# A change to a kernel

A Trainium2 kernel in raw Bass. Each change is traced through the code before it is run; then its result is given, and at the end why.

## The inputs

From the reference program:

~~~python
kernel_name = 'mk_gnn_resnorm_d2_gnn_r8_7307f8'
~~~

The reference program's inputs, by name, type and shape:

~~~text
x: float32 [12500, 160]
src: int32 [200000]
dst: int32 [200000]
edge_attr_16: float32 [200000, 16]
edge_attr_4: float32 [200000, 4]
node_vec1: float32 [12500, 1]
L0_gnn_gamma_s: float32 [64]
L0_gnn_beta_s: float32 [64]
L0_gnn_gamma_v: float32 [32]
L0_gnn_Ws_src: float32 [64, 64]
L0_gnn_Wv_src: float32 [32, 32]
L0_gnn_Ws_dst: float32 [64, 64]
L0_gnn_Wv_dst: float32 [32, 32]
L0_gnn_W_rbf: float32 [16, 224]
L0_gnn_W_alpha: float32 [96, 64]
L0_gnn_alpha_dot: float32 [1, 4, 16]
L0_gnn_Ws_val: float32 [96, 64]
L0_gnn_Wv_val: float32 [128, 32]
L0_gnn_Wg: float32 [64, 32]
L0_gnn_w2_ss: float32 [64]
L0_gnn_w2_sv: float32 [64]
L0_gnn_w2_vs: float32 [32]
L0_gnn_w2_vv0: float32 [32]
L0_gnn_w2_vv1: float32 [32]
L0_gnn_Ws_vlin: float32 [96, 64]
L0_gnn_Wv_vlin: float32 [128, 32]
L0_gnn_Wps: float32 [64, 64]
L0_gnn_Wpv: float32 [32, 32]
L1_gnn_Wfc1: float32 [16, 64]
L1_gnn_Wfc2: float32 [64, 192]
L1_gnn_Wsc0: float32 [64, 64]
L1_gnn_Wsc1: float32 [32, 32]
L1_gnn_Wl1_0: float32 [64, 64]
L1_gnn_Wl1_1: float32 [32, 32]
L1_gnn_Wl2_s: float32 [96, 64]
L1_gnn_Wl2_v: float32 [96, 32]
L1_gnn_Wa: float32 [96, 1]
~~~

## The kernel

This version passes the check below. Parts that the changes do not touch are left out, as marked.

~~~python
import math
from contextlib import ExitStack
import numpy as np
import concourse.bass as bass
from concourse import mybir
P = 128
TILES = 4
GROUP = TILES * P
RING = 4
CS, CV = 64, 32
D = CS + 3 * CV
HEADS, AS, AV = 4, 16, 8
# ... lines 13 to 17 left out
SEG_TILES = 16
# ... lines 19 to 35 left out
def wait(engine, sem, value):
    if not isinstance(value, int) or value > 0:
# ... lines 38 to 80 left out
    first = sb("first", [P, chunks], I32)
# ... lines 82 to 158 left out
def split_weight(nc, dve, whole, rest, parts, parted):
    take = lambda k, source: nc.vector.tensor_copy(parts[:, k, :], source).then_inc(parted, 1)
    leave = lambda k, source: nc.vector.tensor_tensor(rest, source, parts[:, k, :], ALU.subtract).then_inc(parted, 1)
# ... lines 162 to 170 left out
def load_basis(engine, into, basis_d, at, sem):
    row = 0
    for parts in PARTS_OF_PAIRS:
        rows = 16 * parts
        engine.dma_start(into[row:row + rows, :], basis_d[0:rows, bass.ds(at, GROUP)]).then_inc(sem, 16)
        row += rows
def stack_weight(engine, parts, stacked, sem):
    n = parts.shape[0]
    for g, (_, part) in enumerate(PAIRS):
        engine.dma_start(stacked[g * n:(g + 1) * n, :], parts[:, part, :]).then_inc(sem, 16)
# ... lines 181 to 194 left out
def prepare(nc, rbf_d, basis_d, xn, table_src, table_dst, w, ident, issued):
# ... lines 196 to 202 left out
    with ExitStack() as ctx:
# ... lines 204 to 208 left out
        part = sb("part", [P, 2, 3, size], BF16)
# ... lines 210 to 244 left out
        def column(engine, c):
            return c * size if isinstance(c, int) else engine.snap(c * size)
        def copied(n):
            return 1 if isinstance(n, int) and n == 0 else n * 2
        def moved(n):
            return n * 2 + (3 if not isinstance(n, int) or n < items - 1 else 2)
# ... lines 251 to 254 left out
        def _(sp):
# ... lines 256 to 266 left out
            def store(c, r):
                if isinstance(c, int) and c < 0:
# ... lines 269 to 272 left out
            def store_parts(c, r, at):
                if isinstance(c, int) and c < 0:
# ... lines 275 to 277 left out
                for k in range(3):
                    rows = basis_d[k * bases:(k + 1) * bases, :].rearrange("k (a n) -> (k a) n", a=lines)
                    sp.dma_start(rows[:, bass.ds(at, size)], part[:, r, k, :]).then_inc(parts_out[r], 16)
# ... lines 281 to 300 left out
        def _(act):
            def whole_part(c, r, j):
                act.wait_ge(piece_in[r], (j + 1) * 16)
                wait(act, parts_out[r], j * 48)
                nc.scalar.activation(part[:, r, 0, :], piece[:, r, :], ACT.Copy).then_inc(rounded, 1)
            def remaining_part(c, r, k):
                act.wait_ge(left, c * 2 + k)
                nc.scalar.activation(part[:, r, k, :], remain[:, r, :], ACT.Copy).then_inc(rounded, 1)
            def roots(c):
                if not isinstance(c, int) or c < chunks:
# ... lines 311 to 324 left out
            def body(c, r, j):
                for k in range(ITEMS):
                    n, slot = c * ITEMS + k, (k + r) % 2
                    if k < ITEMS - 1 or not isinstance(c, int) or c < chunks - 1:
# ... lines 329 to 333 left out
                    if not isinstance(c, int) or c < chunks - 1:
# ... lines 335 to 348 left out
        def _(pe):
# ... lines 350 to 355 left out
            def body(c, r, j):
                for k in range(ITEMS):
# ... lines 358 to 360 left out
                    elif not isinstance(c, int) or c < chunks - 1:
# ... lines 362 to 371 left out
        def _(dve):
            dve.wait_ge(weights, 16 * n_weights)
            def body(c, r, j):
# ... lines 375 to 395 left out
                nc.vector.tensor_tensor(remain[:, r, :], piece[:, r, :], part[:, r, 0, :],
# ... lines 397 to 413 left out
                nc.vector.tensor_tensor(remain[:, r, :], remain[:, r, :], part[:, r, 1, :],
                                        ALU.subtract).then_inc(left, 1)
            in_pairs(dve, chunks, body)
def edges(nc, walk, idx_d, y_d, rbf_d, table_src, table_dst, h_d, w, ident, logits, issued, dst_windows, dst_i, windows_in):
    groups = idx_d.shape[0]
    T = TILES
    HD = HEADS * AS
    with ExitStack() as ctx:
# ... lines 422 to 481 left out
        idx_in, y_in, rbf_in, gathered = ([sem(f"{n}{r}") for r in range(RING)]
                                          for n in ("idx_in", "y_in", "rbf_in", "gathered"))
# ... lines 484 to 488 left out
        first = sem("first")
# ... lines 490 to 497 left out
        kept = sem("kept")
        leaked = sem("leaked")
        scaled_v = sem("scaled_v")
        FIRST, SECOND, THIRD = 14, 9, 2
        MSG, VY, TURNED, DOT2, DOT3, CROSS3, DONE_S = 4, 5, 6, 7, 8, 10, 12
        MIXED, SUMMED, GV, VY_2, TURNED_2, DOT2_2 = 1, 2, 3, 4, 5, 6
        msg_v = msg[:, :, CS:D].rearrange("p t (x c) -> p t x c", x=3)
        m1_pairs = m1[:, :, MID + CS:MID + 2 * P].rearrange("p t (x k c) -> p t x k c", x=3, k=2)
        m2_pairs = m2[:, :, 0:6 * CV].rearrange("p t (x k c) -> p t x k c", x=3, k=2)
        W_SS, W_VS, W_SV, W_VV0, W_VV1 = 0, CS, MID, MID + CS, MID + CS + CV
        def turn(u, second_tp, k):
            if second_tp:
                return u * 6 + ((5 if isinstance(u, int) and u == groups - 1 else 9) + k)
            return k + 1 if isinstance(u, int) and u == 0 else u * 6 + (k - 1)
        def rounds(engine, body):
            for r in range(RING):
                body(r, r, 0)
            last = groups // RING - 1
            if last > 1:
                with engine.Fori(1, last) as i:
                    for r in range(RING):
                        body(i * RING + r, r, i)
            for r in range(RING):
                body(last * RING + r, r, last)
        def present(u):
            return not isinstance(u, int) or 0 <= u < groups
        block_wise = (w_v1, w_v2, by_head_h1, by_head_h2, w_hs, dot)
        column = lambda v: v.rearrange("(p a) -> p a", a=1)
        alpha_dot = w["alpha_dot"].rearrange("a h k -> h k a")
        val, vlin = w["Wv_val"], w["Wv_vlin"]
        placements = [
            (w_rbf[:, W_SS:W_SS + CS], w["W_rbf"][:, 0:CS]), (w_rbf[:, W_SV:W_SV + CS], w["W_rbf"][:, CS:2 * CS]),
            (w_rbf[:, W_VS:W_VS + CV], w["W_rbf"][:, 2 * CS:2 * CS + CV]),
            (w_rbf[:, W_VV0:WN], w["W_rbf"][:, 2 * CS + CV:WN]), (w_first[:, 0:CS], w["W_alpha"]), (w_first[:, CS:2 * CS], w["Ws_val"]),
            (w_g[:], w["Wg"]),
            (w_v1[0:CS, 0:CV], val[0:CS]), (w_v1[CS:P, CV:2 * CV], val[CS:P]),
            (w_v2[0:CS, 0:CV], val[CS:P]), (w_v2[CS:P, CV:2 * CV], val[CS:P]),
            (by_head_h1[0:CS, 0:CV], vlin[CS:P]), (by_head_h1[CS:P, CV:2 * CV], vlin[CS:P]),
            (by_head_h2[0:CS, 0:CV], vlin[CS:P]), (by_head_h2[CS:MID, CV:CV + HD], w["Ws_vlin"][CS:MID]),
            (by_head_hs[CS:P, 0:HD], w["Ws_vlin"][0:CS]), (by_head_hs[CS:P, HD:HD + CV], vlin[0:CS]),
            (scale_ss[CS:P], column(w["w2_ss"])), (scale_sv[CS:P], column(w["w2_sv"])),
            (scale_2[CS:MID], column(w["w2_vv0"])),
        ]
        for tile, at in ((scale_1, 0), (scale_1, CS), (scale_2, 0)):
            placements += [(tile[at:at + CV], column(w["w2_vs"])), (tile[at + CV:at + CS], column(w["w2_vv1"]))]
        for hd in range(HEADS):
            rows = slice(hd * AS, (hd + 1) * AS)
            placements += [(dot[rows, hd:hd + 1], alpha_dot[hd]),
                           (w_hs[rows, HD + CV + hd:HD + CV + hd + 1], alpha_dot[hd])]
        last_logits = logits[:].rearrange("p t h -> p (t h)")[:, -4 * GROUP:]
        banks = [ps_h[:, n * 512:(n + 1) * 512] for n in range(2)]
        walk_sync, walk_gpsimd, walk_tensor, walk_vector = staircase(nc, ctx, "walk", *walk, ident, banks,
                                                                            last_logits)
        block = ctx.enter_context(nc.Block())
        @block.sync
        def _(sp):
            for u in range(RING):
                sp.dma_start(idx[:, u, :], idx_d[u]).then_inc(idx_in[u], 16)
            walk_sync(sp)
            sp.wait_ge(zeroed, len(block_wise))
            for to, source in placements:
                sp.dma_start(to, source).then_inc(weights, 16)
            sp.wait_ge(parted, 5)
            stack_weight(sp, parts_rbf, stack_rbf, stacked)
            def load(u, r, i):
                at = u * GROUP if isinstance(u, int) else sp.snap(u * GROUP)
                if not isinstance(u, int) or u >= RING:
                    wait(sp, gathered[r], i * 32 * T)
                    sp.dma_start(idx[:, r, :], idx_d[u]).then_inc(idx_in[r], 16)
                wait(sp, radial, u - (RING - 1))
                load_basis(sp, rbf[:, r, :], rbf_d, at, rbf_in[r])
            rounds(sp, load)
            sp.dma_start(dst_i[:], dst_windows).then_inc(windows_in, 16)
        @block.gpsimd
        def _(pool):
            for tile in block_wise:
                nc.gpsimd.memset(tile[:], 0.0).then_inc(zeroed, 1)
            walk_gpsimd(pool)
            def gather(u, r, i):
                if not present(u):
                    return
                pool.wait_ge(idx_in[r], (i + 1) * 16)
                wait(pool, first, (u - RING) * FIRST + MSG if not isinstance(u, int) or u >= RING else 0)
                pool.sem_inc(issued, 1)
                for side, (table, into) in enumerate(((table_src, g_src), (table_dst, g_dst))):
                    if side == 1 and (not isinstance(u, int) or u >= RING):
                        wait(pool, gated, u - RING)
                        pool.sem_inc(issued, 1)
                    for t in range(T):
                        c = side * T + t
                        pool.indirect_dma_start(
                            out=into[:, r, t, :], out_offset=None, in_=table,
                            in_offset=bass.IndirectOffsetOnAxis(ap=idx[:, r, c:c + 1], axis=0),
                        ).then_inc(gathered[r], 16)
            def body(u, r, i):
                gather(u + 3, (r + 3) % RING, i + (r + 3) // RING)
            gather(0, 0, 0)
            nc.gpsimd.memset(h_rows[:], 1.0).then_inc(ones_set, 1)
            gather(1, 1, 0)
            gather(2, 2, 0)
            rounds(pool, body)
        @block.tensor
        def _(pe):
            walk_tensor(pe)
            pe.wait_ge(scaled, 1)
            nc.tensor.transpose(ps_t[0][0:CS, 0:MID], w_first[:, CS:2 * CS], ident[0:MID, 0:MID])
            nc.tensor.transpose(ps_t[0][0:CS, P:P + MID], w_first[:, 0:CS], ident[0:MID, 0:MID]).then_inc(setup, 1)
            pe.wait_ge(scaled, 2)
            nc.tensor.matmul(ps_t[1][0:MID, 0:CV], w_val[:], w_g[:], start=True, stop=True)
            nc.tensor.matmul(ps_t[1][0:MID, CV:CV + HEADS], w_hid[:], dot[:], start=True, stop=True).then_inc(setup, 1)
            pe.wait_ge(scaled, 3)
            pe.wait_ge(stacked, 16 * len(PAIRS))
            def radial_weights(u, r, i):
                pe.wait_ge(rbf_in[r], (i + 1) * 16 * len(PARTS_OF_PAIRS))
                wait(pe, first, u * FIRST)
                for t in range(T):
                    last = nc.tensor.matmul(radial_w[:, t, 0:WN],
                                            rbf[:, r, t * P:(t + 1) * P], stack_rbf[:], start=True, stop=True)
                last.then_inc(radial, 1)
            def turn_block(place, bank, rows):
                wait(pe, taken, place - 2)
                for t in range(T):
                    channels = rows(t).shape[1]
                    last = nc.tensor.transpose(ps_t[bank][0:channels, t * P:(t + 1) * P], rows(t), ident[:])
                last.then_inc(turned, 1)
            def scalars(u):
                pe.wait_ge(first, u * FIRST + DONE_S)
                turn_block(turn(u, False, 0), 0, lambda t: m1[:, t, 0:MID])
            def vectors(u):
                pe.wait_ge(first, (u + 1) * FIRST)
                turn_block(turn(u, False, 1), 1, lambda t: m1[:, t, MID:MID + P])
            def last_block(u):
                turn_block(turn(u, False, 2), 0, lambda t: m1[:, t, MID + P:MID + 2 * P])
            def first_layer(u):
                pe.wait_ge(taken, turn(u, False, 1))
                nc.tensor.matmul(ps_t[1][:], w_first[:], m1t[0:MID, 0, :], start=True, stop=True).then_inc(turned, 1)
            def mix(u):
                pe.wait_ge(taken, turn(u, False, 2))
                wait(pe, gated, u)
                if present(u - 1):
                    pe.wait_ge(second, (u - 1) * SECOND + TURNED_2)
                for t in range(T):
                    tile = slice(t * P, (t + 1) * P)
                    nc.tensor.matmul(mix_v[:, t, 0:VS], m1t[0:MID, 0, tile], w_gate[:], start=True, stop=True)
                    nc.tensor.matmul(mix_v[:, t, VS:VS + 2 * CV], m1t[:, 1, tile], w_v1[:], start=True, stop=True)
                    last = nc.tensor.matmul(mix_v[:, t, VS + 2 * CV:VS + 4 * CV], m1t[:, 2, tile], w_v2[:],
                                            start=True, stop=True)
                last.then_inc(mixed, 1)
            def second_blocks(v):
                if not present(v):
                    return
                pe.wait_ge(second, (v + 1) * SECOND)
                pe.wait_ge(scaled_v, v + 1)
                turn_block(turn(v, True, 0), 0, lambda t: m2[:, t, 0:P])
                turn_block(turn(v, True, 1), 1, lambda t: m2[:, t, P:P + MID])
            def heads(v, slot):
                if not present(v):
                    return
                wait(pe, third, v * THIRD)
                for t in range(T):
                    last = nc.tensor.matmul(mix_h[:, t, HS:HL + HEADS], hidden[:, slot, t * P:(t + 1) * P], w_hs[:],
                                            start=True, stop=True)
                last.then_inc(headed, 1)
            def values(v):
                if not present(v):
                    return
                pe.wait_ge(taken, turn(v, True, 1))
                pe.wait_ge(kept, v + 1)
                for t in range(T):
                    tile = slice(t * P, (t + 1) * P)
                    nc.tensor.matmul(mix_h[:, t, 0:2 * CV], m2t[:, 0, tile], w_h1[:], start=True, stop=True)
# ... lines 669 to 689 left out
        def _(act):
# ... lines 691 to 695 left out
            def take(place, bank, into):
                act.wait_ge(turned, place)
# ... lines 698 to 781 left out
        def _(dve):
# ... lines 783 to 797 left out
            for x in range(2):
                part = slice(x * CV, (x + 1) * CV)
                heads_inmost(w_h1[:, part], by_head_h1[:, part], scale_1[:, 0:1])
# ... lines 801 to 812 left out
            def message(u, r, i):
                dve.wait_ge(gathered[r], (i + 1) * 32 * T)
# ... lines 815 to 949 left out
def softmax(nc, dst_i, windows_in, logits, ident, sums):
    tiles = logits.shape[1]
    parts = tiles // SEG_TILES
    edges_on = SEG_TILES * P
    with ExitStack() as ctx:
# ... lines 955 to 958 left out
        dst = sb("dst", [parts, edges_on + 2])
        breaks = [sb(f"breaks{i}", [parts, edges_on]) for i in range(2)]
        rows = sb("rows", [parts, HEADS, edges_on])
        best = sb("best", [parts, HEADS, edges_on])
        ends = sb("ends", [parts, 2, HEADS])
        breaks4 = sb("breaks4", [parts, 2, HEADS])
        turned_ends = sb("turned_ends", [HEADS, 2, 2 * P])
        carried = sb("carried", [HEADS, 2, parts + 1])
        start = sb("start", [parts, 2, HEADS])
# ... lines 968 to 986 left out
        def _(pe):
            for n in range(HEADS * C4):
# ... lines 989 to 991 left out
                for j in range(4):
                    last = nc.tensor.transpose(ps_in[n % IN][0:parts, j * P:(j + 1) * P],
                                               by_tile[:, c4 * 4 + j, :, hd], ident[:])
                last.then_inc(turned, 1)
            for side, marked, done in ((0, BEFORE_MARKED, BEFORE_CARRIED), (1, AFTER_MARKED, AFTER_CARRIED)):
                pe.wait_ge(own, marked)
                nc.tensor.transpose(ps_c[0:HEADS, 0:parts], ends[:, side, :], ident[0:parts, 0:parts])
                nc.tensor.transpose(ps_c[0:HEADS, P:P + parts], breaks4[:, side, :],
                                    ident[0:parts, 0:parts]).then_inc(ended, 1)
                pe.wait_ge(own, done)
                outer = carried[:, side, 0:parts] if side == 0 else carried[:, side, 1:parts + 1]
                nc.tensor.transpose(ps_c[0:parts, 256:256 + HEADS], outer,
                                    ident[0:HEADS, 0:HEADS]).then_inc(ended, 1)
            for n in range(HEADS * C4):
# ... lines 1006 to 1009 left out
                for j in range(4):
                    at = (c4 * 4 + j) * P
                    last = nc.tensor.transpose(ps_out[n % 2][:, j * P:j * P + parts],
                                               rows[:, hd, at:at + P], ident[0:parts, 0:parts])
                last.then_inc(back, 1)
        @block.scalar
        def _(act):
            for n in range(HEADS * C4):
                hd, c4 = n // C4, n % C4
                act.wait_ge(turned, n + 1)
                nc.scalar.activation(rows[:, hd, c4 * 512:(c4 + 1) * 512], ps_in[n % IN][0:parts, :],
                                     ACT.Copy).then_inc(taken, 1)
            for n in range(HEADS * C4):
                hd, c4 = n // C4, n % C4
                act.wait_ge(back, n + 1)
                nc.scalar.activation(by_tile[:, c4 * 4:c4 * 4 + 4, :, hd],
                                     ps_out[n % 2][:].rearrange("p (c q) -> p c q", c=4)[:, :, 0:parts],
# ... lines 1027 to 1029 left out
        def _(dve):
# ... lines 1031 to 1044 left out
            def mark_outer(side):
# ... lines 1046 to 1052 left out
                d.up(nc.vector.tensor_copy(breaks4[:, side, :],
                                           breaks[side][:, inner:inner + 1].broadcast_to([parts, HEADS])))
            def carry(side):
                dve.wait_ge(ended, 2 * side + 1)
                d.up(nc.vector.tensor_copy(turned_ends[:, side, :].rearrange("h (k q) -> h k q", k=2)[:, :, 0:parts],
                                           ps_c[0:HEADS, 0:2 * P].rearrange("h (k q) -> h k q", k=2)[:, :, 0:parts]))
                outside = 0 if side == 0 else parts
                d.up(nc.vector.memset(carried[:, side, outside:outside + 1], -FAR))
                dve.wait_ge(own, d.n)
                last, broke = turned_ends[:, side, 0:parts], turned_ends[:, side, P:P + parts]
                if side == 0:
                    out = carried[:, side, 1:parts + 1]
                else:
                    out, last, broke = (a[:, ::-1] for a in (carried[:, side, 0:parts], last, broke))
                d.up(nc.vector.tensor_tensor_scan(out=out, data0=broke, data1=last, initial=-FAR,
                                                  op0=ALU.add, op1=ALU.max))
            def take_start(side):
                dve.wait_ge(ended, 2 * side + 2)
                d.up(nc.vector.tensor_copy(start[:, side, :], ps_c[0:parts, 2 * P:2 * P + HEADS]))
# ... lines 1072 to 1111 left out
def reduce_values(nc, h_d, unit_row, b128, until_row, block_row, dst_tiles, weights_of_edges, sums, blocks, iota):
    steps = b128.shape[1]
    groups = h_d.shape[0]
    T = TILES
    PAIR = 2
    UNITS = PAIR * RING
    with ExitStack() as ctx:
# ... lines 1119 to 1154 left out
        def present(s):
            return not isinstance(s, int) or 0 <= s < steps
# ... lines 1157 to 1160 left out
        def _(sp):
            sp.dma_start(dst_i[:], dst_tiles).then_inc(dst_in, 16)
            pairs = h_d.rearrange("(n g) p k -> n p g k", g=PAIR)
            def load(n, r, i):
                if not isinstance(n, int) or n >= RING:
# ... lines 1166 to 1250 left out
def norm_steps(nc, dve, issued, d, z, tuples, moments, spread, root, rinv, rooted, round_, out, between=lambda: None):
# ... lines 1252 to 1264 left out
    for b in range(CHUNK):
        for part, lo, hi in out:
            last = d.up(nc.vector.tensor_scalar(part[:, b, :], z[:, b, lo:hi], moments[:, b, 0:1], rinv[:, b:b + 1],
                                                ALU.subtract, ALU.mult))
    dve.wait_ge(d.sem, last)
def middle(nc, xn, sums, factor_d, table, resid_d, idx_d, sources, sources_in, w, w1, ident, issued):
    chunks = xn.shape[0] // P // CHUNK
    with ExitStack() as ctx:
# ... lines 1273 to 1302 left out
        def place(lo, hi, side, scalars, vectors):
# ... lines 1304 to 1308 left out
        place(wp_a, wp_b, 0, w["Wps"], w["Wpv"])
        for side, (ws, wv) in enumerate((("Wl1_0", "Wl1_1"), ("Wsc0", "Wsc1"))):
            place(wl_a, wl_b, side, w1[ws], w1[wv])
        def lanes_of(k):
            return P if k < CHUNK else (JOINTS[k - CHUNK][1] - JOINTS[k - CHUNK][0]) * CV
        def base(c):
            return c * ITEMS if isinstance(c, int) and c < 2 else (c - 1) * (2 * ITEMS)
        def rows_base(c):
            if isinstance(c, int) and c >= chunks - 2:
                return (chunks - 1) * 2 * ITEMS + (c - (chunks - 2)) * ITEMS
            return (c + 1) * (2 * ITEMS) + ITEMS
        def copied(n):
            return 1 if isinstance(n, int) and n == 0 else n * 2
        def moved(n):
            return n * 2 + (3 if not isinstance(n, int) or n < chunks * ITEMS * 2 - 1 else 2)
        def within(c):
            return not isinstance(c, int) or 0 <= c < chunks
# ... lines 1326 to 1356 left out
        def _(act):
# ... lines 1358 to 1376 left out
            def averages(c, r):
# ... lines 1378 to 1385 left out
                first_one = isinstance(c, int) and c == 1
                items(base(c), r if isinstance(c, int) and c < 2 else 0, move,
# ... lines 1388 to 1414 left out
        def _(pe):
            pe.wait_ge(scaled, 3)
            pe.wait_ge(zeroed, 4)
            def turn(rows, k, slot):
                most, last = rows
                if k < CHUNK:
                    part = most[:, k, :]
                else:
                    first, end = JOINTS[k - CHUNK]
                    part = last[:, first:end, :].rearrange("p b f -> p (b f)")
                nc.tensor.transpose(pt[slot][0:lanes_of(k), 0:P], part, ident[:]).then_inc(turned, 1)
# ... lines 1426 to 1446 left out
            def averages(c, r, turn_next):
                items(base(c), r if isinstance(c, int) and c < 2 else 0,
# ... lines 1449 to 1466 left out
        def _(dve):
# ... lines 1468 to 1471 left out
            def average(c, r, j):
# ... lines 1473 to 1483 left out
                for lo, size, at in (*((x * AV, AV, CS + x * CV) for x in range(3)), (3 * AV, AS, 0)):
                    part = agg[:, r, :, at:at + HEADS * size] if at < P else agg_last[:, r]
                    into = part.rearrange("p b (h k) -> p b k h", h=HEADS)
# ... lines 1487 to 1527 left out
def edges1(nc, idx_d, y_d, rbf_d, table, unit_row, slot_row, b128, keep, until_row, sources, sources_in, w1, iota, room, sums_d, issued):
    steps = b128.shape[1]
    groups = idx_d.shape[0]
    T = TILES
# ... lines 1532 to 1535 left out
    with ExitStack() as ctx:
# ... lines 1537 to 1543 left out
        def of_room(at, *shape):
            part = free[:, at:at + math.prod(shape)]
            names = "xyz"[:len(shape)]
            return part.rearrange(f"p ({' '.join(names)}) -> p {' '.join(names)}", **dict(zip(names, shape)))
# ... lines 1548 to 1564 left out
        apart = of_room(RING * T * (ACC1 + P), 2, T, P)
        onehot = of_room(RING * T * ACC1, RING, T, P)
        b128_back = of_room(RING * T * (ACC1 + P) + 2 * T * P + RING * ACC1, steps)
        keep_back = of_room(RING * T * (ACC1 + P) + 2 * T * P + RING * ACC1 + steps, steps)
        acc = of_room(RING * T * (ACC1 + P) + 2 * T * P, RING, ACC1)
        ps_h = [ctx.enter_context(nc.psum_tensor(f"f_ps_h{i}", [P, 512], F32)) for i in range(2)]
        ps_w = [ctx.enter_context(nc.psum_tensor(f"f_ps_w{i}", [P, 1024], F32)) for i in range(2)]
        of_tiles = [ps[:].rearrange("p (t k) -> p t k", t=T) for ps in ps_w]
        y_of_tiles = [ps[:, :, WE:WE + 3] for ps in of_tiles]
        ps_a = [ctx.enter_context(nc.psum_tensor(f"f_ps_a{i}", [P, 512], F32)) for i in range(2)]
        weights, scaled, parted, stacked = sem("weights"), sem("scaled"), sem("parted"), sem("stacked")
        attrs_in, rbf_in, stored = (ring_sem(n, RING) for n in ("attrs_in", "rbf_in", "stored"))
        gathered = ring_sem("gathered", RING)
        hid, silu, radial, weighted, product, hot, multiplied, added, copied, landed = (
            sem(n) for n in ("hid", "silu", "radial", "weighted", "product", "hot", "multiplied", "added", "copied",
                             "landed"))
        near = sem("near")
        PRODUCT = 8
        def rounds(engine, body, size=steps):
            for r in range(RING):
                body(r, r, 0)
            last = size // RING - 1
            with engine.Fori(1, last) as i:
                for r in range(RING):
                    body(i * RING + r, r, i)
            for r in range(RING):
                body(last * RING + r, r, last)
        def numbered_rounds(engine, load, body, size=steps):
            given = load(0)
            for r in range(RING):
                body(r, r, 0, given[r])
            last = size // RING - 1
            with engine.Fori(1, last) as i:
                given = load(i * RING)
                for r in range(RING):
                    body(i * RING + r, r, i, given[r])
            given = load(last * RING)
            for r in range(RING):
                body(last * RING + r, r, last, given[r])
        def present(s):
            return not isinstance(s, int) or 0 <= s < steps
        def ahead(r, i, by):
            return (r + by) % RING, i + (r + by) // RING
        block = ctx.enter_context(nc.Block())
        @block.sync
        def _(sp):
            sp.dma_start(w_1[:], w1["Wfc1"]).then_inc(weights, 16)
            for half in range(2):
                into = w_2[half * CS:(half + 1) * CS]
                for at, source, n in ((W0, 0, CS), (W2, 2 * CS, CV), (W1, CS, CS), (W3, 2 * CS + CV, CV)):
                    sp.dma_start(into[:, at:at + n], w1["Wfc2"][:, source:source + n]).then_inc(weights, 16)
            sp.wait_ge(parted, 5)
            stack_weight(sp, parts_1, stack_1, stacked)
            sp.wait_ge(turned_round, 6)
            def units(s):
                return numbers(nc, ENGINE.SP, unit_back, s, groups - 1)
            def body(s, r, i, unit):
                at = sp.snap(unit * GROUP)
                wait(sp, hid, s - (RING - 1))
                load_basis(sp, rbf[:, r, :], rbf_d, at, rbf_in[r])
                wait(sp, weighted, s - (RING - 1))
                sp.dma_start(y[:, r], y_d[unit]).then_inc(attrs_in[r], 16)
                wait(sp, near, (s - (RING - 1)) * 2)
                sp.dma_start(dst[:, r, :], idx_d[unit][:, T:2 * T]).then_inc(attrs_in[r], 16)
            numbered_rounds(sp, units, body)
        @block.gpsimd
        def _(pool):
            pool.wait_ge(sources_in, 16)
            def tell(r, part):
                pool.wait_ge(gathered[r], (part + 1) * 16 * T)
                pool.sem_inc(landed, 1)
            def copy(u, place):
                nc.gpsimd.tensor_copy(src[:, place, :],
                                      sources[:, bass.ds((groups - RING - u) * T, RING * T)]).then_inc(copied, 1)
            def fetch(part, place, first, last=False):
                u = part * RING
                pool.wait_ge(copied, part + 1)
                pool.sem_inc(issued, 1)
                for r in range(RING):
                    if not first:
                        until = pool.value_load(until_back[0:1, bass.ds(u - UNITS + r, 1)], min_val=1, max_val=steps)
                        pool.wait_ge(product, until * PRODUCT)
                        pool.sem_inc(issued, 1)
                    for t in range(T):
                        at = (RING - 1 - r) * T + t
                        pool.indirect_dma_start(
                            out=rows_of_units[:, (place * RING + r) * T + t, :], out_offset=None, in_=table,
                            in_offset=bass.IndirectOffsetOnAxis(ap=src[:, place, at:at + 1], axis=0),
                        ).then_inc(gathered[r], 16)
                    if r == 1 and not last:
                        copy(u + RING, (place + 1) % PARTS)
                    tell(r, part)
            parts = groups // RING
            turns = parts // PARTS
            copy(0, 0)
            for place in range(PARTS):
                fetch(place, place, True)
            pool.wait_ge(turned_round, 6)
            with pool.Fori(1, turns) as turn:
                for place in range(PARTS):
                    fetch(turn * PARTS + place, place, False)
            for part in range(turns * PARTS, parts):
                fetch(part, part % PARTS, False, part == parts - 1)
        @block.tensor
        def _(pe):
            pe.wait_ge(scaled, 1)
            pe.wait_ge(stacked, 16 * len(PAIRS))
            def hidden_layer(s, r, i):
                if not present(s):
                    return
                pe.wait_ge(rbf_in[r], (i + 1) * 16 * len(PARTS_OF_PAIRS))
                wait(pe, silu, s - 1)
                for half in range(2):
                    last = nc.tensor.matmul(ps_h[r % 2][half * CS:(half + 1) * CS, 0:HALF], stack_1[:],
                                            rbf[:, r, half * HALF:(half + 1) * HALF], start=True, stop=True)
                last.then_inc(hid, 1)
            def radial_weights(s, r, i):
                if not present(s):
                    return
                pe.wait_ge(silu, s + 1)
                wait(pe, product, (s - 1) * PRODUCT)
                for n in range(T // 2):
                    for half in range(2):
                        t = half * 2 + n
                        rows = slice(half * CS, (half + 1) * CS)
                        last = nc.tensor.matmul(ps_w[r % 2][:, t * 256:t * 256 + WE],
                                                hidden[rows, r % 2, n * P:(n + 1) * P], w_2[rows, :],
                                                start=True, stop=True)
                last.then_inc(radial, 1)
            def sums(s, r, i):
                slot = r % 2
                pe.wait_ge(hot, s + 1)
                wait(pe, added, s - 1)
                pe.wait_ge(product, (s + 1) * PRODUCT)
                for t in range(T):
                    last = nc.tensor.matmul(ps_a[slot][:, 0:ACC1], onehot[:, r, t, :], q[:, r, t, :],
                                            start=t == 0, stop=t == T - 1)
                last.then_inc(multiplied, 1)
            def body(s, r, i):
                hidden_layer(s + AHEAD + 1, *ahead(r, i, AHEAD + 1))
                radial_weights(s + AHEAD, *ahead(r, i, AHEAD))
                sums(s, r, i)
            hidden_layer(0, 0, 0)
            for s in range(AHEAD):
                hidden_layer(s + 1, (s + 1) % RING, (s + 1) // RING)
                radial_weights(s, s, 0)
            rounds(pe, body)
        @block.scalar
        def _(act):
            def activate(s, r, i):
                if not present(s):
                    return
                act.wait_ge(hid, s + 1)
                wait(act, radial, s - 1)
                nc.scalar.activation(hidden[:, r % 2, :], ps_h[r % 2][:, 0:HALF], ACT.Silu,
                                     scale=1.0 / math.sqrt(16.0)).then_inc(silu, 1)
            def take_weights(s, r, i):
                if not present(s):
                    return
                act.wait_ge(attrs_in[r], (i + 1) * 32)
                act.wait_ge(radial, s + 1)
                nc.scalar.activation(y_of_tiles[r % 2], y[:, r, :, 1:4], ACT.Copy)
                for t in range(T):
                    of_tile = of_tiles[r % 2][:, t, 0:MID]
                    last = nc.scalar.activation(of_tile, of_tile, ACT.Copy, scale=y[:, r, t, 0:1])
                last.then_inc(weighted, 1)
            def hots(s, r, i):
                if not present(s):
                    return
                act.wait_ge(attrs_in[r], (i + 1) * 32)
                wait(act, hot, s - 1)
                nc.scalar.activation(rel[:, r % 2, :], dst[:, r, :], ACT.Identity, bias=b128_back[:, bass.ds(s, 1)],
                                     scale=-1.0).then_inc(near, 1)
                act.wait_ge(near, s * 2 + 1)
                for t in range(T):
                    last = nc.scalar.activation(apart[:, r % 2, t, :], iota[:], ACT.Abs,
                                                bias=rel[:, r % 2, t:t + 1])
                last.then_inc(near, 1)
                wait(act, multiplied, s - (RING - 1))
                act.wait_ge(near, s * 2 + 2)
                nc.scalar.activation(onehot[:, r], apart[:, r % 2], ACT.Relu, bias=1.0, scale=-1.0).then_inc(hot, 1)
            def slots(s):
                if isinstance(s, int) and s < RING:
                    return [None] * RING
                return numbers(nc, ENGINE.Activation, slot_back, s - RING, sums_d.shape[0] - 1)
            def store(s, r, slot):
# ... lines 1751 to 1773 left out
        def _(dve):
# ... lines 1775 to 1817 left out
            def add(s, r, i):
# ... lines 1819 to 1824 left out
                if isinstance(s, int) and s == 0:
# ... lines 1826 to 1835 left out
def final(nc, sums_d, factor_d, resid_d, out, w1, ident, issued):
# ... lines 1837 to 1839 left out
    with ExitStack() as ctx:
# ... lines 1841 to 1867 left out
        def copied(n):
            return 1 if isinstance(n, int) and n == 0 else n * 2
        def moved(n):
            return n * 2 + (3 if not isinstance(n, int) or n < blocks - 1 else 2)
        placements = []
        def place(at, column, source):
            row, n = 0, source.shape[0]
            while row < n:
                part, lane = divmod(at + row, P)
                size = min(n - row, P - lane)
                placements.append((w_c[lane:lane + size, part, column:column + source.shape[1]],
                                   source[row:row + size, :]))
                row += size
        place(0, 0, w1["Wa"])
        place(0, 1, w1["Wl2_s"])
        for x in range(3):
            place((1 + x) * MID, 1 + CS + x * CV, w1["Wl2_v"])
        def present(c):
            return not isinstance(c, int) or c >= 0
        @block.sync
        def _(sp):
# ... lines 1889 to 1894 left out
            def body(c, r, j):
                wait(sp, turned, (c - 1) * CHUNK)
                sp.dma_start(sums[:, r], sv[c]).then_inc(sums_in[r], 16)
                if not isinstance(c, int) or c >= 2:
# ... lines 1899 to 1913 left out
        def _(pe):
# ... lines 1915 to 1928 left out
            def body(c, r, j):
                for b in range(CHUNK):
# ... lines 1931 to 1933 left out
                    elif not isinstance(c, int) or c < chunks - 1:
# ... lines 1935 to 1939 left out
        def _(act):
# ... lines 1941 to 1948 left out
            def body(c, r, j):
                for b in range(CHUNK):
                    n, slot = c * CHUNK + b, (b + r) % 2
                    if b < CHUNK - 1 or not isinstance(c, int) or c < chunks - 1:
# ... lines 1953 to 2092 left out
~~~

## The check

Each version is built for the chip and then run in the instruction-level simulator with its race detector on. The run must end, and the outputs must be finite and agree with the reference within bounds. A version can fail by a data race, a semaphore race, a deadlock, NaN or inf, wrong values, a read of memory that it has not written, or a refusal by the build. The simulator fills memory that was never written with NaN and refuses most reads of bytes that still belong to an earlier tile.

## Change 1, to the kernel above

~~~diff
--- before.py
+++ after.py
@@ -578,11 +578,15 @@
                     return
                 pool.wait_ge(idx_in[r], (i + 1) * 16)
                 wait(pool, first, (u - RING) * FIRST + MSG if not isinstance(u, int) or u >= RING else 0)
+                if not isinstance(u, int) or u > 0:
+                    pool.wait_ge(gathered[(r - 1) % RING], (i if r else i - 1) * 32 * T + 16 * (2 * T - 1))
                 pool.sem_inc(issued, 1)
                 for side, (table, into) in enumerate(((table_src, g_src), (table_dst, g_dst))):
                     if side == 1 and (not isinstance(u, int) or u >= RING):
                         wait(pool, gated, u - RING)
                         pool.sem_inc(issued, 1)
+                    if side == 1:
+                        pool.wait_ge(gathered[r], i * 32 * T + 16 * (T - 1))
                     for t in range(T):
                         c = side * T + t
                         pool.indirect_dma_start(
~~~

### Trace

1. Hunk, in `gather(u, r, i)` on the gpsimd queue. (a) For every u except the integer 0, a new wait on `gathered[(r - 1) % RING]` at `(i if r else i - 1) * 32 * T + 16 * (2 * T - 1)`, before the first `pool.sem_inc(issued, 1)`. (b) At side 1, a new wait on `gathered[r]` at `i * 32 * T + 16 * (T - 1)`, before the four g_dst gathers. No buffer, bank, shape or increment changes.

2. Units. T = 4, so one group issues 2 sides × 4 = 8 indirect DMAs, each `.then_inc(gathered[r], 16)`. A slot therefore gains 128 per trip, which is `32 * T`. The existing readers ask for whole trips: `dve.wait_ge(gathered[r], (i + 1) * 32 * T)` and, in `load`, `wait(sp, gathered[r], i * 32 * T)`. Wait (a) asks for 112 above the previous trips, which is seven of eight DMAs. Wait (b) asks for 48 above them, which is three of the four side-0 DMAs.

3. Is the index in (a) right? gather(1,1,0): slot 0, value 0·128+112 = 112, group 0. gather(2,2,0): slot 1, 112. Round body r=0, i=0: gather(3,3,0): slot 2, 112. Body r=1, i=0: gather(4,0,1): slot 3, (1−1)·128+112 = 112, group 3. In the Fori with i=1, r=0: gather(7,3,1): slot 2, 128+112 = 240, group 6. Body r=1: gather(8,0,2): slot 3, (2−1)·128+112 = 240, group 7. In the last round `present` drops u ≥ groups before the wait is reached. Each value names the seventh completion of group u−1, so the index agrees. With r a Python int, the choice `i if r else i - 1` is also resolved while tracing, and u=0 never reaches it.

4. Can Pool hang on (a) or (b)? Group u−1's eight DMAs precede (a) in Pool's program, and the four side-0 DMAs precede (b). An issued DMA waits on no semaphore, so its increments come without further help from Pool. Slot r−1 reaches 128·(trip)+128, above the threshold; slot r reaches at least 128·i+64, above 128·i+48. No cycle is formed: SP's reload of `idx` for a later group depends on complete trips, and these are still issued.

5. Are earlier trips out of the way at (b)? gather first does `pool.wait_ge(idx_in[r], (i + 1) * 16)`. For i ≥ 1 that load was issued by SP after `wait(sp, gathered[r], i * 32 * T)`, so all earlier trips on slot r have landed. Hence the 48 must come from the four side-0 DMAs of this trip alone. The same reasoning covers slot r−1 in (a): only group u−1's eight DMAs can supply the 112.

6. Which increments then meet the waits? At (b), u=0: four DMAs in flight, from t=0 to t=3, all raise `gathered[0]` by 16, and nothing waits between them. The threshold is 48. DMAs 0,1,2 meet it; so do 0,1,3 or 1,2,3. Does issue on one queue fix the order? The Trainium skill's DMA page denies this: each DMA posts its +1s from up to 16 engines that finish independently, completion is not FIFO per issuing engine, and nothing orders DMAs across engines. It adds that when DMAs in flight share one semaphore, an intermediate count does not tell which bytes landed, since a later DMA's early completions can fill it. So 48 may even be made of partial shares of all four. No printed line orders the four increments, and the question stays open as a fault.

7. The same at (a): gather(1,1,0) waits for 112 on `gathered[0]` with all eight DMAs of group 0 possibly still in flight. Wait (b) of group 0 guaranteed only 48 by count, so any of the eight may be the missing one. This repeats in every group, including the loop.

8. Does some data rely on the partial counts? The overwrites of g_src and of g_dst still rest on `first`, and the reads in `message` on the full 128 per trip. No access loses an ordering, so values and memory races are untouched. What is ambiguous is the wait itself: different increments can satisfy it, whichever data is at stake.

9. Other places: both waits are on Pool's own queue over an existing semaphore, so no operand or space question arises. The `issued` increments keep their number. The ones-`memset` of `h_rows` between gather(0) and gather(1) stays ahead of (a).

10. Weighing: indices are right, no hang, no altered data order. The finding is that 48 of 64 and 112 of 128 are waited for on a semaphore raised by concurrent, unordered DMAs. With the race detector on, a semaphore race is forecast, met first at (b) in gather(0,0,0). What remains open is whether the detector treats DMAs of one queue as completing in order; in that case the version would pass.

Verdict before the run: it fails with a semaphore race (chance of passing: 14 in 100).

### Result

The version failed with a semaphore race.

~~~text
SemaphoreRace: Pool (I-1346) waits for semaphore $137 e_gathered0 >= 48, which can be met by Pool (I-1334) (incremented it to 16), Pool (I-1337) (incremented it to 32), Pool (I-1340) (incremented it to 48) and also by Pool (I-1337) (incremented it to 32), Pool (I-1340) (incremented it to 48), Pool (I-1343) (incremented it to 64): on hardware the wait may pass after either.
~~~

## Trying a fix

Step 6 found it. The wait for `e_gathered0 >= 48` is the side-1 wait of `gather(0, 0, 0)`; I-1334, I-1337, I-1340 and I-1343 are its four side-0 gathers, any three sufficing. Step 7's 112 of 128 is the same slip. Each wait must count every increment already issued.

~~~diff
--- before.py
+++ after.py
@@ -580,5 +580,5 @@
                 wait(pool, first, (u - RING) * FIRST + MSG if not isinstance(u, int) or u >= RING else 0)
                 if not isinstance(u, int) or u > 0:
-                    pool.wait_ge(gathered[(r - 1) % RING], (i if r else i - 1) * 32 * T + 16 * (2 * T - 1))
+                    pool.wait_ge(gathered[(r - 1) % RING], (i + 1 if r else i) * 32 * T)
                 pool.sem_inc(issued, 1)
                 for side, (table, into) in enumerate(((table_src, g_src), (table_dst, g_dst))):
@@ -587,5 +587,5 @@
                         pool.sem_inc(issued, 1)
                     if side == 1:
-                        pool.wait_ge(gathered[r], i * 32 * T + 16 * (T - 1))
+                        pool.wait_ge(gathered[r], i * 32 * T + 16 * T)
                     for t in range(T):
                         c = side * T + t
~~~

The waits now ask for 64 and 128 above earlier trips, exactly what four and eight issued gathers supply. Every further increment of the slot is issued behind the wait, so no other subset can meet it. Gathers already issued need nothing more from Pool, so no hang is expected. Slot 3 before group 4 asks for 1 * 128, which matches group 3. The left-out uses of `issued` carry a small risk, since Pool now raises it later. Chance of passing: 94 in 100.

The patched version passed the check.

The run confirms that the patched version passes the whole check; it was not run on a chip. The patch cures the fault and keeps both throttling waits. It gives up the overlap that the change left open: the last side-0 gather must now land before side 1 starts, and the eighth gather of a group before the next group starts. The two edited waits ran together, so neither is proven alone. The remark on the left-out uses of `issued` was a guess; this run shows no harm from them.

## Why change 1 failed

The rule that decides the case is on the Trainium skill's DMA page: DMAs issued from one queue finish independently, and an intermediate count on a shared semaphore does not say which have landed.

Before the change Pool had no wait on a partial count here. `message` waits for `(i + 1) * 32 * T`, and every `idx` reload waits for whole trips.

On a chip the early pass would only release Pool sooner. No printed access relies on 48 or 112, since the original `first`, `gated` and full-trip waits all remain. So only the checker objects here; no chip run shows it.

The trace in hindsight. The forecast was right, and by the reported cause. Step 6 decided it: four unordered increments of 16 against a threshold of 48. Step 10 also placed the first report correctly, at the side-1 wait in `gather(0, 0, 0)`.

Recounted, 128 per trip, 112, 48 and 240 all hold.

The result settles the doubt left in step 10: the detector does not take gathers of one queue as completing in order. Step 7's second fault, the 112 wait, is not named by the message and was not run alone; the patched version raises it to the full 128 together with the other. Step 4's argument that Pool cannot hang carries over to the raised thresholds, and the patched version did end. Step 8's view that no data relied on the partial counts is supported by the printed code.

To carry over. When a change adds a wait on a semaphore that several DMAs in flight share, compare its threshold with the total those DMAs can add: anything below the full total can be met by different ones, even when they were issued from one queue, unless the increments that the wait leaves out are ordered after the wait or after the increments that it counts.
